# A change to a kernel

A Trainium2 kernel in raw Bass. Each change is traced through the code before it is run; then its result is given, and at the end why.

## The inputs

From the reference program:

~~~python
kernel_name = 'mk_decoder_preln_d1_seqx_r8_08f2de'
~~~

The reference program's inputs, by name, type and shape:

~~~text
x: float32 [16, 128, 256]
ctx_2048: float32 [16, 128, 256]
L0_attn_wq: float32 [256, 256]
L0_attn_bq: float32 [256]
L0_attn_wk: float32 [256, 256]
L0_attn_bk: float32 [256]
L0_attn_wv: float32 [256, 256]
L0_attn_bv: float32 [256]
L0_attn_wo: float32 [256, 256]
L0_attn_bo: float32 [256]
L0_xattn_Wq: float32 [128, 128]
L0_xattn_bq: float32 [128]
L0_xattn_Wk: float32 [128, 128]
L0_xattn_bk: float32 [128]
L0_xattn_Wv: float32 [128, 128]
L0_xattn_bv: float32 [128]
L0_xattn_Wo: float32 [128, 128]
L0_xattn_bo: float32 [128]
L0_ffn_Wr: float32 [32, 256]
L0_ffn_br: float32 [32]
L0_ffn_W1: float32 [32, 128, 256]
L0_ffn_W2: float32 [32, 256, 128]
L0_ffn_Ws1: float32 [256, 256]
L0_ffn_Ws2: float32 [256, 256]
~~~

## The kernel

This version passes the check below. Parts that the changes do not touch are left out, as marked.

~~~python
from contextlib import ExitStack
import concourse.bass as bass
from concourse import mybir
F32 = mybir.dt.float32
F32R = mybir.dt.float32r
BF16 = mybir.dt.bfloat16
ALU = mybir.AluOpType
ACT = mybir.ActivationFunctionType
AX = mybir.AxisListType
P = 128
EPS = 1e-5
ROUTED_SCALE = 2.5
FIRST, LAST = 4, 16
STAGES = ("SA", "SB", "X1", "X2", "R")
SLOTS = """
p1 0, ln3a, ln1a
x2c 0, p1 1, ln3b, ln1b
x2c 1, p1 2, x3T
x2c 2, x2c 3, p1 3, xT
x2c 4, mT, logits
x2c 5, x1c 0, xpv 0, qk
x2c 6, x1c 1, gates 0
# ... lines 23 to 36 left out
SCRIPT = [s.strip() for line in SLOTS.strip().splitlines() for s in line.split(",")]
SCORES, EXPS = ("p1", "x1c"), ("p2", "x2c")
STAGE_OF = {"p1": "SB", "p2": "SB", "mT": "SB", "pv": "SB", "norm": "SB", "attnT": "SB", "wo": "SB", "ln2a": "SB",
# ... lines 40 to 42 left out
def decoder_layer(nc, x, ctx_in, wqkv, qk_bias, v_bias, wo, bo, xw, xqk_bias, xv_bias, xbo, wr, br, experts, eye,
                  out, gates_dram):
    B, T, D = x.shape
    H = 16
    HD = D // H
    XH = T // H
    E = wr.shape[2]
    NE = experts.shape[0]
    SCALE = float(D) ** -0.5
    XSCALE = float(T) ** -0.5
    NX = D // P
    assert T == P and D == 2 * P and 3 * 2 * HD == 96 and 3 * 4 * XH == 96 and NE % 2 == 0
    class Turn:
        def __init__(self, pair, parity):
            self.it = pair * 2 + parity
            self.pair = pair
            self.parity = parity
        def batch(self, stage, back=0):
            return self.it - (STAGES.index(stage) + back)
        def side(self, stage):
            return (self.parity + STAGES.index(stage)) % 2
        def earlier_on_side(self, stage):
            return self.pair + (self.parity - STAGES.index(stage)) // 2
        def has(self, stage):
            return not isinstance(self.it, int) or 0 <= self.batch(stage) < B
        def steps(self):
            for s in SCRIPT:
                name, _, n = s.partition(" ")
                if self.has(STAGE_OF[name]):
                    yield name, int(n or 0)
    def turns(eng):
        for it in range(FIRST):
            yield Turn(it // 2, it % 2)
        with eng.Fori(FIRST // 2, LAST // 2) as pair:
            yield Turn(pair, 0)
            yield Turn(pair, 1)
        for it in range(LAST, B + len(STAGES) - 1):
            yield Turn(it // 2, it % 2)
    def ring(turn, kinds, step, n):
        def each(it):
            return sum(1 for s in SCRIPT if s.split()[0] in kinds and 0 <= it - STAGES.index(STAGE_OF[s.split()[0]]) < B)
        if isinstance(turn.it, int):
            before = sum(each(it) for it in range(turn.it))
        else:
            before = (turn.it - FIRST) * each(FIRST) + sum(each(it) for it in range(FIRST))
        within = [s for s in turn.steps() if s[0] in kinds].index((step, n))
        return within % 2, before + within + 1
    with ExitStack() as stack:
        def sb(name, shape, dt=F32):
            return stack.enter_context(nc.sbuf_tensor(name, shape, dt))
        def sem(name):
            return stack.enter_context(nc.semaphore(name))
# ... lines 95 to 112 left out
        xn = [sb(f"xn{i}", [P, D]) for i in range(3)]
        exponents = sb("exponents", [P, E + 1])
        xnT = sb("xnT", [P, 2, T])
        qk_full = sb("qk_full", [P, 4, T])
        qk_hi = sb("qk_hi", [P, 4, T])
        qk_lo = sb("qk_lo", [P, 4, T])
        Q3 = [sb(f"Q3_{i}", [98, 8, 2, T]) for i in range(2)]
        K3 = [sb(f"K3_{i}", [98, 8, T]) for i in range(2)]
        V1 = [sb(f"V1_{i}", [P, H, 32]) for i in range(2)]
        negmax = sb("negmax", [P, H])
        max_hi = sb("max_hi", [H, T])
        max_lo = sb("max_lo", [H, T])
        probs = sb("probs", [P, H, T])
        pv_sb = sb("pv_sb", [P, 4, T])
        rsum = sb("rsum", [P, H])
        attn = sb("attn", [P, D])
        attnT = sb("attnT", [P, 2, T])
        x_bo = sb("x_bo", [P, D])
        xqk_full = sb("xqk_full", [P, 2, D])
        xqk_hi = sb("xqk_hi", [P, 2, D])
        xqk_lo = sb("xqk_lo", [P, 2, D])
        XQ3 = [sb(f"XQ3_{i}", [98, 4, 4, D]) for i in range(2)]
        XK3 = [sb(f"XK3_{i}", [98, 4, D]) for i in range(2)]
        XV1 = [sb(f"XV1_{i}", [P, NX, H, 32]) for i in range(2)]
        xnegmax = sb("xnegmax", [P, NX, H])
        xmax_hi = sb("xmax_hi", [H, D])
        xmax_lo = sb("xmax_lo", [H, D])
        xprobs = sb("xprobs", [P, NX, H, D])
        xpv_sb = sb("xpv_sb", [P, 4, D])
# ... lines 142 to 145 left out
        x3T = sb("x3T", [P, 2, B * T])
# ... lines 147 to 165 left out
        inv_total = sb("inv_total", [P, 1])
        gates = sb("gates", [P, E])
        root_gates = sb("root_gates", [P, E])
        gatesT = sb("gatesT", [E, T])
        w_sb = [sb(f"w_sb{i}", [P, 4, P]) for i in range(2)]
        groot = [probs[:, 8 * i:8 * i + 8, :].rearrange("p (a h) t -> p a (h t)", a=2) for i in range(2)]
        act1 = [xprobs[:, 0, 2 * i:2 * i + 2, :].rearrange("p a t -> p (a t)") for i in range(4)]
        act2 = [xprobs[:, 1, 2 * i:2 * i + 2, :].rearrange("p a t -> p (a t)") for i in range(4)]
        zeros = sb("zeros", [P, 512], BF16)
        ones = sb("ones", [64, (NE - E) * B * T // 64])
        bank = [stack.enter_context(nc.psum_tensor(f"bank{i}", [P, 512], F32)) for i in range(8)]
        score_ring, exp_ring, pv_bank, A, Bk = bank[0:2], bank[2:4], bank[4:6], bank[6], bank[7]
        loaded_w, loaded_x, loaded_ctx = sem("loaded_w"), sem("loaded_x"), [sem("loaded_ctx0"), sem("loaded_ctx1")]
        cleared, consts_set, pool_consts = sem("cleared"), sem("consts_set"), sem("pool_consts")
# ... lines 180 to 185 left out
        exps_in, exps_done = sem("exps_in"), sem("exps_done")
# ... lines 187 to 191 left out
        pv_in, pv_copied, norm_in = sem("pv_in"), sem("pv_copied"), sem("norm_in")
# ... lines 193 to 198 left out
        xpv_in = sem("xpv_in")
# ... lines 200 to 202 left out
        x3T_in, x3T_now_done, x3T_kept = sem("x3T_in"), sem("x3T_now_done"), sem("x3T_kept")
        logits_in, logits_done, neg_exp_done = sem("logits_in"), sem("logits_done"), sem("neg_exp_done")
        gate_steps = sem("gate_steps")
        root_done, gT_in, gatesT_done, gates_stored = sem("root_done"), sem("gT_in"), sem("gatesT_done"), sem("gates_stored")
        GATE_STEPS = 19
        GATE_PARTS = (0, 4, 8, 11, 14, 16)
        ones_stored = sem("ones_stored")
        passed = sem("passed")
        w_loaded = [sem("w_loaded0"), sem("w_loaded1")]
        groot_loaded = [sem("groot_loaded0"), sem("groot_loaded1")]
        hidden_in, act1_done, act2_done, expert_added = sem("hidden_in"), sem("act1_done"), sem("act2_done"), sem("expert_added")
        half_in, half_added, out_stored = sem("half_in"), sem("half_added"), sem("out_stored")
        def after(eng, s, batch, n=1, k=0, by=1):
            if isinstance(batch, int) and batch < 0:
                return
            eng.wait_ge(s, (batch * n + k + 1) * by)
        def after_alone(eng, s, batch, n=1, k=0, by=1):
            if isinstance(batch, int):
                after(eng, s, batch, n, k, by)
            else:
                after(eng, s, batch, n, k, by)
                eng.sem_inc(passed, 1)
        A_USES = [("x3T", x3T_now_done, 1, 0), ("xT", xnT_done, 1, 0), ("v", v_done, 1, 0),
                  ("norm", attn_done, 1, 0), ("wo", x1_done, 1, 0), ("xnorm0", xattn_done, 2, 0), ("gT", gatesT_done, 1, 0),
                  ("xattnT", xattnT_done, 1, 0), ("xv", xv_done, 1, 0)]
        B_USES = [("mT", max_lo_done, 1, 0), ("logits", logits_done, 1, 0), ("qk", qk_full_done, 1, 0),
# ... lines 229 to 232 left out
        def bank_free(eng, turn, uses, name):
            at = [u[0] for u in uses].index(name)
            order = [(u, 0) for u in reversed(uses[:at])] + [(u, 1) for u in reversed(uses)]
            for (use, s, n, k), back in order:
                b = turn.batch(STAGE_OF[use.rstrip("01")], back)
                if not isinstance(b, int) or 0 <= b < B:
                    after(eng, s, b, n, k)
                    return
        block = stack.enter_context(nc.Block())
        @block.sync
        def _(sp):
            for dst, src in ((xres[:, 0, :], x[0]), (eye_sb[:], eye)):
                sp.dma_start(dst, src).then_inc(loaded_x, 16)
            for dst, src in ((wqkv_sb[:], wqkv), (qkb_sb[:], qk_bias), (vb_sb[:], v_bias), (wo_sb[:], wo), (bo_sb[:], bo),
                             (xw_sb[:], xw), (xqkb_sb[:], xqk_bias), (xvb_sb[:], xv_bias), (xbo_sb[:], xbo), (wr_sb[:], wr),
                             (br_sb[:], br), (xres[:, 1:B, :], x[1:B].rearrange("b t d -> t b d"))):
                sp.dma_start(dst, src).then_inc(loaded_w, 16)
            for i in range(2):
                sp.dma_start(ctx_sb[i][:], ctx_in[i]).then_inc(loaded_ctx[i], 16)
            sp.wait_ge(consts_set, 1)
            for turn in turns(sp):
                for name, n in turn.steps():
                    b, side = turn.batch(STAGE_OF[name]), turn.side(STAGE_OF[name])
                    if name == "qk":
                        after_alone(sp, qk_hi_done, b)
                        after_alone(sp, qk_lo_done, b)
                        after_alone(sp, pv_in, b - 2)
                        for c, qs in enumerate((qk_hi, qk_hi, qk_lo)):
                            for odd in range(2):
                                r = 32 * c + 16 * odd
                                sp.dma_start(Q3[side][r:r + 16, :, odd, :], qs[:, odd, :]).then_inc(q_placed, 16)
                    elif name == "xqk":
                        after_alone(sp, xqk_hi_done, b)
                        after_alone(sp, xqk_lo_done, b)
                        after_alone(sp, xpv_in, b - 2, 4, 3)
                        for c, qs in enumerate((xqk_hi, xqk_hi, xqk_lo)):
                            for hh in range(4):
                                r = 32 * c + 8 * hh
                                sp.dma_start(XQ3[side][r:r + 8, :, hh, :],
                                             qs[32 * hh:32 * hh + 32, 0, :]).then_inc(xq_placed, 16)
                    elif name == "xv" and not (isinstance(b, int) and b + 2 >= B):
                        after_alone(sp, xv_in, b)
                        sp.dma_start(ctx_sb[side][:], ctx_in[b + 2]).then_inc(loaded_ctx[side], 16)
                    elif name == "gT":
                        after_alone(sp, gatesT_done, b)
                        sp.dma_start(gates_dram[0:E, bass.ds(b * T, T)], gatesT[:]).then_inc(gates_stored, 16)
            sp.wait_ge(gates_stored, B * 16)
            sp.wait_ge(ones_stored, 16)
            def load(j, half, it):
                for side in range(2):
                    if not (isinstance(it, int) and it == 0):
                        sp.wait_ge(expert_added, it * 4 - 2 + 2 * side)
                    sp.dma_start(w_sb[side][:], experts[j * 2 + side]).then_inc(w_loaded[side], 16)
                    row = gates_dram[bass.ds(j * 2 + side, 1), 1024 * half:1024 * half + 1024]
                    sp.dma_start(probs[:, 8 * side:8 * side + 8, :].rearrange("p h t -> p (h t)"),
                                 row.to_broadcast([P, 1024])).then_inc(groot_loaded[side], 16)
            load(0, 0, 0)
            with sp.Fori(1, NE // 2) as j:
                load(j, 0, j)
            with sp.Fori(0, NE // 2) as j:
                load(j, 1, j + NE // 2)
            for half in range(2):
                for t in range(8):
                    i = 8 * half + t
                    sp.wait_ge(half_added, i + 1)
                    sp.dma_start(out[i], xres[:, i, :]).then_inc(out_stored, 16)
            sp.wait_ge(out_stored, 16 * B)
        @block.gpsimd
        def _(pool):
            nc.gpsimd.memset(exponents[:, 0:E], 0.5)
            nc.gpsimd.memset(exponents[:, E:E + 1], -0.5)
            nc.gpsimd.memset(ones[:], 1.0).then_inc(pool_consts, 1)
            pool.wait_ge(pool_consts, 1)
            pool.dma_start(gates_dram[E:NE, :].rearrange("e (a t) -> (e a) t", a=64 // (NE - E)), ones[:]).then_inc(ones_stored, 16)
            for turn in turns(pool):
                for name, n in turn.steps():
                    b, side = turn.batch(STAGE_OF[name]), turn.side(STAGE_OF[name])
                    if name in ("ln1a", "ln2a", "ln3a"):
                        i = int(name[2]) - 1
                        after_alone(pool, mv_done[i], b)
                        nc.gpsimd.tensor_scalar(var_eps[i][:], mean_var[i][:, 1:2], EPS, None, ALU.add).then_inc(ve_done[i], 1)
                        after(pool, ve_done[i], b)
                        nc.gpsimd.tensor_tensor(rstd[i][:], var_eps[i][:], exponents[:, E:E + 1],
                                                ALU.pow).then_inc(rstd_done[i], 1)
                    elif name == "qk":
                        after(pool, qk_hi_done, b)
                        after(pool, q_placed, b - 1, 6, 5, 16)
                        after(pool, k_placed, b - 1, 6, 5, 16)
                        nc.gpsimd.tensor_tensor(qk_lo[:].bitcast(F32R), qk_full[:], qk_hi[:], ALU.subtract).then_inc(qk_lo_done, 1)
                        after_alone(pool, qk_lo_done, b)
                        after_alone(pool, pv_in, b - 2)
                        for c, ks in enumerate((qk_hi, qk_lo, qk_hi)):
                            for odd in range(2):
                                r = 32 * c + 16 * odd
                                pool.dma_start(K3[side][r:r + 16, :, :], ks[:, 2 + odd, :]).then_inc(k_placed, 16)
                    elif name == "p2" and n == 0:
                        if isinstance(b, int):
                            pool.wait_ge(loaded_w, 12 * 16)
                        after(pool, x1_done, b - 1)
                        nc.gpsimd.tensor_tensor(x_bo[:], xres[:, b, :], bo_sb[:], ALU.add).then_inc(x_bo_done, 1)
                    elif name == "xqk":
                        after(pool, xqk_hi_done, b)
                        after(pool, xq_placed, b - 1, 12, 11, 16)
                        after(pool, xk_placed, b - 1, 3, 2, 16)
                        nc.gpsimd.tensor_tensor(xqk_lo[:].bitcast(F32R), xqk_full[:], xqk_hi[:],
                                                ALU.subtract).then_inc(xqk_lo_done, 1)
                        after_alone(pool, xqk_lo_done, b)
                        after_alone(pool, xpv_in, b - 2, 4, 3)
                        for c, ks in enumerate((xqk_hi, xqk_lo, xqk_hi)):
                            pool.dma_start(XK3[side][32 * c:32 * c + 32, :, :], ks[:, 1, :]).then_inc(xk_placed, 16)
                    elif name == "x3T":
                        after(pool, x3T_now_done, b)
                        nc.gpsimd.tensor_copy(x3T[:, :, bass.ds(b * T, T)], x3T_now[:]).then_inc(x3T_kept, 1)
                    elif name == "gates" and n == 5:
                        after(pool, gate_steps, b, GATE_STEPS, GATE_STEPS - 1)
                        after(pool, gT_in, b - 1)
                        nc.gpsimd.tensor_tensor(root_gates[:], gates[:], exponents[:, 0:E], ALU.pow).then_inc(root_done, 1)
        @block.scalar
        def _(act):
            nc.scalar.preload_act_table(ACT.Exp)
            for turn in turns(act):
                for name, n in turn.steps():
                    b, side = turn.batch(STAGE_OF[name]), turn.side(STAGE_OF[name])
                    if name == "xT":
                        after(act, xT_in, b)
                        after(act, v_in, b - 1)
                        nc.scalar.copy(xnT[:], A[:, 0:2 * T].rearrange("p (c t) -> p c t", c=2)).then_inc(xnT_done, 1)
                    elif name == "qk":
                        after(act, qk_full_done, b)
                        after(act, qk_lo_done, b - 1)
                        after(act, q_placed, b - 1, 6, 5, 16)
                        after(act, k_placed, b - 1, 6, 5, 16)
                        nc.scalar.copy(qk_hi[:].bitcast(F32R), qk_full[:]).then_inc(qk_hi_done, 1)
                    elif name == "v":
                        after(act, v_in, b)
                        after(act, pv_in, b - 2)
                        act.wait_ge(consts_set, 1)
                        nc.scalar.copy(V1[side][:, :, 0:HD], A[:, 0:D].rearrange("p (h d) -> p h d", h=H)).then_inc(v_done, 1)
                    elif name == "mT":
                        after(act, mT_in, b)
                        after(act, max_placed, b - 1, 2, 1, 16)
                        nc.scalar.copy(max_hi[:].bitcast(F32R), Bk[0:H, 0:T]).then_inc(max_hi_done, 1)
                        after(act, max_hi_done, b)
                        act.dma_start(Q3[side][96:97], max_hi[:]).then_inc(max_placed, 16)
                        after(act, max_lo_done, b)
                        act.dma_start(Q3[side][97:98], max_lo[:]).then_inc(max_placed, 16)
                    elif name == "p2":
                        slot, k = ring(turn, EXPS, name, n)
# ... lines 381 to 409 left out
                    elif name == "xmT":
                        after(act, xmT_in, b)
                        after(act, xmax_placed, b - 1, 2, 1, 16)
                        nc.scalar.copy(xmax_hi[:].bitcast(F32R), Bk[0:H, 0:D]).then_inc(xmax_hi_done, 1)
                        after(act, xmax_hi_done, b)
                        act.dma_start(XQ3[side][96:97], xmax_hi[:]).then_inc(xmax_placed, 16)
                        after(act, xmax_lo_done, b)
                        act.dma_start(XQ3[side][97:98], xmax_lo[:]).then_inc(xmax_placed, 16)
                    elif name == "xattnT":
                        after(act, xattnT_in, b)
# ... lines 420 to 426 left out
                    elif name == "x3T":
                        after(act, x3T_in, b)
                        after(act, x3T_kept, b - 1)
                        after(act, logits_in, b - 1)
                        nc.scalar.copy(x3T_now[:], A[:, 0:2 * T].rearrange("p (c t) -> p c t", c=2)).then_inc(x3T_now_done, 1)
                    elif name == "logits":
                        after(act, logits_done, b)
                        nc.scalar.activation(neg_exp[:], logits[:], ACT.Exp, scale=-1.0).then_inc(neg_exp_done, 1)
                    elif name == "gT":
                        after(act, gT_in, b)
                        after(act, gates_stored, b - 1, 1, 0, 16)
                        nc.scalar.copy(gatesT[:], A[0:E, 0:T]).then_inc(gatesT_done, 1)
            def squares(it):
                for u in range(4):
                    act.wait_ge(act1_done, it * 4 + u + 1)
                    if not (isinstance(it, int) and it == 0):
                        act.wait_ge(expert_added, it * 4 + u - 3)
                    nc.scalar.activation(act2[u], act1[u], ACT.Square).then_inc(act2_done, 1)
            squares(0)
            with act.Fori(1, NE) as it:
                squares(it)
        @block.vector
        def _(dve):
            nc.vector.memset(zeros[:], 0.0)
            for i in range(2):
                nc.vector.memset(Q3[i][:], 0.0)
# ... lines 453 to 466 left out
            def norm_stats(i, b):
                after_alone(dve, st_done[i], b - 1)
                nc.vector.bn_stats(stats[i][:], xres[:, b, :]).then_inc(st_done[i], 1)
                after_alone(dve, st_done[i], b)
                nc.vector.bn_aggr(mean_var[i][:], stats[i][:]).then_inc(mv_done[i], 1)
            def norm_rows(i, b):
                after(dve, rstd_done[i], b)
                nc.vector.tensor_scalar(xn[i][:], xres[:, b, :], mean_var[i][:, 0:1], rstd[i][:], ALU.subtract,
                                        ALU.mult).then_inc(xn_done[i], 1)
            def choose_experts(b, part):
                taken = [GATE_PARTS[part]]
                def step(ins, alone=False):
                    taken[0] += 1
                    ins.then_inc(gate_steps, 1)
                    (after_alone if alone else after)(dve, gate_steps, b, GATE_STEPS, taken[0] - 1)
                if part == 0:
                    after(dve, neg_exp_done, b)
                    step(nc.vector.tensor_scalar(one_plus[:], neg_exp[:], 1.0, None, ALU.add))
                    step(nc.vector.reciprocal(sig[:], one_plus[:]))
                    sg = sig[:].rearrange("p (g a c) -> p g a c", g=8, a=2)
                    nc.vector.tensor_tensor(pair_max[:], sg[:, :, :, 0], sg[:, :, :, 1], ALU.max).then_inc(gate_steps, 1)
                    nc.vector.tensor_tensor(pair_min[:], sg[:, :, :, 0], sg[:, :, :, 1], ALU.min).then_inc(gate_steps, 1)
                    taken[0] += 2
                elif part == 1:
                    after(dve, gate_steps, b, GATE_STEPS, 3)
                    nc.vector.tensor_tensor(top1[:], pair_max[:, :, 0], pair_max[:, :, 1], ALU.max).then_inc(gate_steps, 1)
                    nc.vector.tensor_tensor(top2a[:], pair_max[:, :, 0], pair_max[:, :, 1], ALU.min).then_inc(gate_steps, 1)
                    taken[0] += 2
                    step(nc.vector.tensor_tensor(top2b[:], pair_min[:, :, 0], pair_min[:, :, 1], ALU.max))
                    nc.vector.tensor_tensor(top2[:], top2a[:], top2b[:], ALU.max).then_inc(gate_steps, 1)
                    taken[0] += 1
                elif part == 2:
                    after(dve, gate_steps, b, GATE_STEPS, 7)
                    step(nc.vector.tensor_tensor(group_w[:, 4:12], top1[:], top2[:], ALU.add), alone=True)
                    step(nc.vector.max(top_groups[:], group_w[:]), alone=True)
                    nc.vector.match_replace(groups_marked[:], top_groups[:], group_w[:], -1.0).then_inc(gate_steps, 1)
                    taken[0] += 1
                elif part == 3:
                    after(dve, gate_steps, b, GATE_STEPS, 10)
                    step(nc.vector.scalar_tensor_tensor(
                        out=masked[:, 2:2 + E].rearrange("p (g a) -> p g a", g=8),
                        in0=groups_marked[:, 4:12].unsqueeze(2).to_broadcast([P, 8, 4]), scalar=-1.0,
                        in1=sig[:].rearrange("p (g a) -> p g a", g=8), op0=ALU.is_equal, op1=ALU.mult), alone=True)
                    step(nc.vector.max(top_experts[:], masked[:]), alone=True)
                    nc.vector.match_replace(experts_marked[:], top_experts[:], masked[:], -1.0).then_inc(gate_steps, 1)
                    taken[0] += 1
                elif part == 4:
                    after(dve, gate_steps, b, GATE_STEPS, 13)
                    step(nc.vector.scalar_tensor_tensor(out=chosen[:], in0=experts_marked[:, 2:2 + E], scalar=-1.0,
                                                        in1=sig[:], op0=ALU.is_equal, op1=ALU.mult))
                    nc.vector.tensor_reduce(total[:], chosen[:], AX.X, ALU.add).then_inc(gate_steps, 1)
                    taken[0] += 1
                else:
                    after(dve, gate_steps, b, GATE_STEPS, 15)
                    step(nc.vector.tensor_scalar(total_eps[:], total[:], 1e-20, None, ALU.add))
                    step(nc.vector.reciprocal(inv_total[:], total_eps[:]))
                    after(dve, root_done, b - 1)
                    nc.vector.tensor_scalar(gates[:], chosen[:], inv_total[:], ROUTED_SCALE, ALU.mult,
                                            ALU.mult).then_inc(gate_steps, 1)
                    taken[0] += 1
                assert taken[0] == (GATE_PARTS + (GATE_STEPS,))[part + 1]
# ... lines 528 to 611 left out
                    elif name == "logits":
                        after(dve, logits_in, b)
                        after(dve, neg_exp_done, b - 1)
                        nc.vector.tensor_tensor(logits[:], Bk[:, 0:E], br_sb[:], ALU.add).then_inc(logits_done, 1)
                    elif name == "gates":
                        choose_experts(b, n)
            def gated_relus(it):
                for u in range(4):
                    side, blk = u // 2, u % 2
                    if blk == 0:
                        dve.wait_ge(groot_loaded[side], (it + 1) * 16)
                    dve.wait_ge(hidden_in, it * 4 + u + 1)
                    if not (isinstance(it, int) and it == 0):
                        dve.wait_ge(act2_done, it * 4 + u - 3)
                    nc.vector.scalar_tensor_tensor(out=act1[u], in0=bank[4 + u][:], scalar=0.0, in1=groot[side][:, blk, :],
                                                   op0=ALU.max, op1=ALU.mult).then_inc(act1_done, 1)
            def add_half(half):
                dve.wait_ge(half_in, half + 1)
                for t in range(8):
                    nc.vector.tensor_tensor(xres[:, 8 * half + t, :], bank[t // 2][:, (t % 2) * D:(t % 2 + 1) * D],
                                            xres[:, 8 * half + t, :], ALU.add).then_inc(half_added, 1)
            gated_relus(0)
            with dve.Fori(1, NE // 2) as it:
                gated_relus(it)
            add_half(0)
            with dve.Fori(NE // 2, NE) as it:
                gated_relus(it)
            add_half(1)
        @block.tensor
        def _(pe):
            def r(ap):
                return ap.bitcast(F32R)
            def ring_slot(turn, kinds, name, n, read):
                slot, k = ring(turn, kinds, name, n)
                if not isinstance(k, int) or k > 2:
                    pe.wait_ge(read, k - 2)
                return slot
# ... lines 649 to 651 left out
            for turn in turns(pe):
                for name, n in turn.steps():
# ... lines 654 to 664 left out
                    elif name == "p2":
                        if n == 0:
                            after(pe, max_placed, b, 2, 1, 16)
                        slot = ring_slot(turn, EXPS, name, n, exps_done)
                        for i in range(2):
                            g = 2 * n + i
                            mm = pe.matmul(exp_ring[slot][:, i * 2 * T:(i + 1) * 2 * T], r(K3[side][:, g, :]),
                                           r(Q3[side][:, g, :, :]), start=True, stop=True)
                        mm.then_inc(exps_in, 1)
                    elif name == "x1c":
                        if n == 0:
                            after(pe, xq_placed, b, 12, 11, 16)
                            after(pe, xk_placed, b, 3, 2, 16)
                        slot = ring_slot(turn, SCORES, name, n, scores_max)
# ... lines 679 to 682 left out
                        mm.then_inc(scores_in, 1)
                    elif name == "x2c":
                        if n == 0:
                            after(pe, xmax_placed, b, 2, 1, 16)
                        g, kt, pair = n // 4, n // 2 % 2, n % 2
                        slot = ring_slot(turn, EXPS, name, n, exps_done)
                        pe.matmul(exp_ring[slot][:], r(XK3[side][:, g, kt * P:(kt + 1) * P]),
                                  r(XQ3[side][:, g, 2 * pair:2 * pair + 2, :]), start=True, stop=True).then_inc(exps_in, 1)
                    elif name == "xT":
                        after(pe, xn_done[0], b)
                        bank_free(pe, turn, A_USES, "xT")
                        for c in range(2):
                            mm = pe.transpose(A[:, c * T:(c + 1) * T], xn[0][:, c * P:(c + 1) * P], eye_sb[:])
                        mm.then_inc(xT_in, 1)
# ... lines 697 to 791 left out
                    elif name == "y":
                        after(pe, xattnT_done, b)
                        bank_free(pe, turn, B_USES, "y")
                        pe.matmul(Bk[:, 0:D], xw_sb[:, 3, :], xattnT[:], start=True, stop=True).then_inc(y_in, 1)
                    elif name == "x3T":
                        after(pe, xn_done[2], b)
# ... lines 798 to 812 left out
            pe.wait_ge(gatesT_done, B)
            pe.wait_ge(x3T_kept, B)
            def clear_half(half):
                if half:
                    pe.wait_ge(half_added, 8 * half)
                for i in range(4):
                    pe.matmul(bank[i][:], zeros[:, 0:P], zeros[:], start=True, stop=False, skip_group_check=True)
            def expert_pair(it, half):
                def hidden(u):
                    side, blk = u // 2, u % 2
                    if blk == 0:
                        pe.wait_ge(w_loaded[side], (it + 1) * 16)
                    if not (isinstance(it, int) and it == 0):
                        pe.wait_ge(act1_done, it * 4 + u - 3)
                    at = 1024 * half + 512 * blk
                    for c in range(2):
                        mm = pe.matmul(bank[4 + u][:], w_sb[side][:, c, :], x3T[:, c, at:at + 512], start=(c == 0), stop=(c == 1))
                    mm.then_inc(hidden_in, 1)
                def output(u):
                    side, blk = u // 2, u % 2
                    pe.wait_ge(act2_done, it * 4 + u + 1)
                    for t in range(4):
                        tile = 4 * blk + t
                        mm = pe.matmul(bank[tile // 2][:, (tile % 2) * D:(tile % 2 + 1) * D], act2[u][:, t * P:(t + 1) * P],
                                       w_sb[side][:, 2:4, :], start=False, stop=False, skip_group_check=True)
                    mm.then_inc(expert_added, 1)
                hidden(0)
                hidden(1)
                output(0)
                hidden(2)
                output(1)
                hidden(3)
                output(2)
                output(3)
            def close_half():
                for i in range(4):
                    mm = pe.matmul(bank[i][:], zeros[:, 0:P], zeros[:], start=False, stop=True, skip_group_check=True)
                mm.then_inc(half_in, 1)
            clear_half(0)
            expert_pair(0, 0)
            with pe.Fori(1, NE // 2) as it:
                expert_pair(it, 0)
            close_half()
            clear_half(1)
            with pe.Fori(NE // 2, NE) as it:
                expert_pair(it, 1)
            close_half()
def kernel(**inputs):
    import numpy as np
    import concourse.bacc as bacc
    from concourse.bass_utils import run_bass_kernel_spmd
    def f(name):
        return np.asarray(inputs[name])
    rows = np.arange(P)
    order = [(2 * (rows % 8) + odd) * 16 + rows // 8 for odd in range(2)]
    wq, wk, wv = f("L0_attn_wq"), f("L0_attn_wk"), f("L0_attn_wv")
    bq, bk = f("L0_attn_bq"), f("L0_attn_bk")
    cols = [wq[:, order[0]], wq[:, order[1]], wk[:, order[0]], wk[:, order[1]], wv[:, 0:P], wv[:, P:2 * P]]
    wqkv = np.stack(cols, axis=1).reshape(2, P, 6, P).transpose(1, 0, 2, 3)
    qk_bias = np.stack([bq[order[0]], bq[order[1]], bk[order[0]], bk[order[1]]], axis=1)
    xorder = (4 * (rows % 4) + rows // 32) * 8 + rows // 4 % 8
    xw = np.stack([f("L0_xattn_Wq")[xorder].T, f("L0_xattn_Wk")[xorder].T, f("L0_xattn_Wv").T, f("L0_xattn_Wo").T], axis=1)
    xqk_bias = np.stack([f("L0_xattn_bq")[xorder], f("L0_xattn_bk")[xorder]], axis=1)
    W1 = np.concatenate([f("L0_ffn_W1"), f("L0_ffn_Ws1").reshape(2, P, 256)])
    W2 = np.concatenate([f("L0_ffn_W2"), f("L0_ffn_Ws2").reshape(256, 2, P).transpose(1, 0, 2)])
    w1 = W1.transpose(0, 2, 1).reshape(-1, 2, P, P).transpose(0, 2, 1, 3)
    w2 = W2.transpose(0, 2, 1).reshape(-1, P, 2, P)
    arrays = {
        "x": f("x"), "ctx_in": f("ctx_2048"), "wqkv": wqkv, "qk_bias": qk_bias,
        "v_bias": f("L0_attn_bv").reshape(2, P).T,
        "wo": f("L0_attn_wo").reshape(2, P, 256).transpose(1, 0, 2),
        "bo": np.broadcast_to(f("L0_attn_bo"), (P, 256)),
        "xw": xw, "xqk_bias": xqk_bias, "xv_bias": f("L0_xattn_bv")[:, None], "xbo": f("L0_xattn_bo")[:, None],
        "wr": f("L0_ffn_Wr").T.reshape(2, P, -1).transpose(1, 0, 2),
        "br": np.broadcast_to(f("L0_ffn_br"), (P, 32)),
        "experts": np.concatenate([w1, w2], axis=2), "eye": np.eye(P, dtype=np.float32),
    }
    arrays = {k: np.ascontiguousarray(v) for k, v in arrays.items()}
    nc = bacc.Bacc("TRN2", target_bir_lowering=False, num_devices=1)
    args = [nc.dram_tensor(k, v.shape, mybir.dt.from_np(v.dtype), kind="ExternalInput").ap() for k, v in arrays.items()]
    out = nc.dram_tensor("out", (16, P, 256), F32, kind="ExternalOutput").ap()
    gates_dram = nc.dram_tensor("gates_dram", (34, 16 * P), F32, kind="Internal").ap()
    decoder_layer(nc, *args, out, gates_dram)
    r = run_bass_kernel_spmd(nc, [arrays], core_ids=[0])
    return r.results[0]["out"]
~~~

## The check

Each version is built for the chip and then run in the instruction-level simulator with its race detector on. The run must end, and the outputs must be finite and agree with the reference within bounds. A version can fail by a data race, a semaphore race, a deadlock, NaN or inf, wrong values, a read of memory that it has not written, or a refusal by the build. The simulator fills memory that was never written with NaN and refuses most reads of bytes that still belong to an earlier tile.

## Change 1, to the kernel above

~~~diff
--- before.py
+++ after.py
@@ -116,8 +116,8 @@
         qk_full = sb("qk_full", [P, 4, T])
         qk_hi = sb("qk_hi", [P, 4, T])
         qk_lo = sb("qk_lo", [P, 4, T])
-        Q3 = [sb(f"Q3_{i}", [98, 8, 2, T]) for i in range(2)]
-        K3 = [sb(f"K3_{i}", [98, 8, T]) for i in range(2)]
+        Q3 = [sb(f"Q3_{i}", [P, 8, 2, T]) for i in range(2)]
+        K3 = [sb(f"K3_{i}", [P, 8, T]) for i in range(2)]
         V1 = [sb(f"V1_{i}", [P, H, 32]) for i in range(2)]
         negmax = sb("negmax", [P, H])
         max_hi = sb("max_hi", [H, T])
@@ -131,8 +131,8 @@
         xqk_full = sb("xqk_full", [P, 2, D])
         xqk_hi = sb("xqk_hi", [P, 2, D])
         xqk_lo = sb("xqk_lo", [P, 2, D])
-        XQ3 = [sb(f"XQ3_{i}", [98, 4, 4, D]) for i in range(2)]
-        XK3 = [sb(f"XK3_{i}", [98, 4, D]) for i in range(2)]
+        XQ3 = [sb(f"XQ3_{i}", [P, 4, 4, D]) for i in range(2)]
+        XK3 = [sb(f"XK3_{i}", [P, 4, D]) for i in range(2)]
         XV1 = [sb(f"XV1_{i}", [P, NX, H, 32]) for i in range(2)]
         xnegmax = sb("xnegmax", [P, NX, H])
         xmax_hi = sb("xmax_hi", [H, D])
@@ -169,8 +169,11 @@
         gatesT = sb("gatesT", [E, T])
         w_sb = [sb(f"w_sb{i}", [P, 4, P]) for i in range(2)]
         groot = [probs[:, 8 * i:8 * i + 8, :].rearrange("p (a h) t -> p a (h t)", a=2) for i in range(2)]
-        act1 = [xprobs[:, 0, 2 * i:2 * i + 2, :].rearrange("p a t -> p (a t)") for i in range(4)]
-        act2 = [xprobs[:, 1, 2 * i:2 * i + 2, :].rearrange("p a t -> p (a t)") for i in range(4)]
+        act1, act2 = [[xprobs[:, k, 2 * i:2 * i + 2, :].rearrange("p a t -> p (a t)") for i in range(4)] for k in range(2)]
+        act2_hi = [K3[i // 2][:, i % 2 * 4:i % 2 * 4 + 4, :].rearrange("p a t -> p (a t)") for i in range(4)]
+        act2_lo = [XK3[i // 2][:, i % 2 * 2:i % 2 * 2 + 2, :].rearrange("p a t -> p (a t)") for i in range(4)]
+        w_hi, w_lo = [[Q3[i][:, 2 * k:2 * k + 2].rearrange("p a b t -> p (a b) t") for i in range(2)] for k in range(2)]
+        x3_hi, x3_lo = [XQ3[i][:].rearrange("p a b d -> p (a b d)").rearrange("p (c t) -> p c t", c=2) for i in range(2)]
         zeros = sb("zeros", [P, 512], BF16)
         ones = sb("ones", [64, (NE - E) * B * T // 64])
         bank = [stack.enter_context(nc.psum_tensor(f"bank{i}", [P, 512], F32)) for i in range(8)]
@@ -210,7 +213,11 @@
         passed = sem("passed")
         w_loaded = [sem("w_loaded0"), sem("w_loaded1")]
         groot_loaded = [sem("groot_loaded0"), sem("groot_loaded1")]
+        w1_hi_done, w2_hi_done = sem("w1_hi_done"), sem("w2_hi_done")
+        w1_split, w2_split = sem("w1_split"), sem("w2_split")
+        x3_hi_done, x3_split = sem("x3_hi_done"), sem("x3_split")
         hidden_in, act1_done, act2_done, expert_added = sem("hidden_in"), sem("act1_done"), sem("act2_done"), sem("expert_added")
+        act2_split = sem("act2_split")
         half_in, half_added, out_stored = sem("half_in"), sem("half_added"), sem("out_stored")
         def after(eng, s, batch, n=1, k=0, by=1):
             if isinstance(batch, int) and batch < 0:
@@ -276,13 +283,21 @@
                     elif name == "gT":
                         after_alone(sp, gatesT_done, b)
                         sp.dma_start(gates_dram[0:E, bass.ds(b * T, T)], gatesT[:]).then_inc(gates_stored, 16)
-            sp.wait_ge(gates_stored, B * 16)
-            sp.wait_ge(ones_stored, 16)
             def load(j, half, it):
                 for side in range(2):
                     if not (isinstance(it, int) and it == 0):
-                        sp.wait_ge(expert_added, it * 4 - 2 + 2 * side)
+                        sp.wait_ge(w2_split, it * 2 - 1 + side)
+                        sp.sem_inc(passed, 1)
                     sp.dma_start(w_sb[side][:], experts[j * 2 + side]).then_inc(w_loaded[side], 16)
+                for side in range(2):
+                    if isinstance(it, int) and it == 0:
+                        if side == 0:
+                            sp.wait_ge(gates_stored, B * 16)
+                            sp.wait_ge(ones_stored, 16)
+                            sp.wait_ge(pv_in, B)
+                    else:
+                        sp.wait_ge(act1_done, it * 4 - 2 + 2 * side)
+                        sp.sem_inc(passed, 1)
                     row = gates_dram[bass.ds(j * 2 + side, 1), 1024 * half:1024 * half + 1024]
                     sp.dma_start(probs[:, 8 * side:8 * side + 8, :].rearrange("p h t -> p (h t)"),
                                  row.to_broadcast([P, 1024])).then_inc(groot_loaded[side], 16)
@@ -347,6 +362,24 @@
                         after(pool, gate_steps, b, GATE_STEPS, GATE_STEPS - 1)
                         after(pool, gT_in, b - 1)
                         nc.gpsimd.tensor_tensor(root_gates[:], gates[:], exponents[:, 0:E], ALU.pow).then_inc(root_done, 1)
+            pool.wait_ge(pv_in, B)
+            def split(it):
+                for side in range(2):
+                    first = isinstance(it, int) and it == 0
+                    e = 2 * it + side
+                    for w, (hi_done, split_done) in enumerate(((w1_hi_done, w1_split), (w2_hi_done, w2_split))):
+                        at = slice(2 * w, 2 * w + 2)
+                        if w == 0:
+                            pool.wait_ge(w_loaded[side], (it + 1) * 16)
+                        if not first:
+                            pool.wait_ge((hidden_in, expert_added)[w], 4 * it - 2 + 2 * side)
+                        nc.gpsimd.tensor_copy(w_hi[side][:, at].bitcast(F32R), w_sb[side][:, at]).then_inc(hi_done, 1)
+                        pool.wait_ge(hi_done, e + 1)
+                        nc.gpsimd.tensor_tensor(w_lo[side][:, at].bitcast(F32R), w_sb[side][:, at], w_hi[side][:, at],
+                                                ALU.subtract).then_inc(split_done, 1)
+            split(0)
+            with pool.Fori(1, NE) as it:
+                split(it)
         @block.scalar
         def _(act):
             nc.scalar.preload_act_table(ACT.Exp)
@@ -436,13 +469,24 @@
                         after(act, gT_in, b)
                         after(act, gates_stored, b - 1, 1, 0, 16)
                         nc.scalar.copy(gatesT[:], A[0:E, 0:T]).then_inc(gatesT_done, 1)
+            def split_input(block):
+                if block == 0:
+                    act.wait_ge(x3T_kept, B)
+                    act.wait_ge(xpv_in, 4 * B)
+                at = slice(block * 512, block * 512 + 512)
+                nc.scalar.copy(x3_hi[:, :, at].bitcast(F32R), x3T[:, :, at]).then_inc(x3_hi_done, 1)
             def squares(it):
                 for u in range(4):
                     act.wait_ge(act1_done, it * 4 + u + 1)
                     if not (isinstance(it, int) and it == 0):
                         act.wait_ge(expert_added, it * 4 + u - 3)
+                    nc.scalar.activation(act2_hi[u].bitcast(F32R), act1[u], ACT.Square)
                     nc.scalar.activation(act2[u], act1[u], ACT.Square).then_inc(act2_done, 1)
+            for block in range(2):
+                split_input(block)
             squares(0)
+            for block in range(2, 4):
+                split_input(block)
             with act.Fori(1, NE) as it:
                 squares(it)
         @block.vector
@@ -615,27 +659,47 @@
                         nc.vector.tensor_tensor(logits[:], Bk[:, 0:E], br_sb[:], ALU.add).then_inc(logits_done, 1)
                     elif name == "gates":
                         choose_experts(b, n)
-            def gated_relus(it):
+            def split_input(block):
+                at = slice(block * 512, block * 512 + 512)
+                dve.wait_ge(x3_hi_done, block + 1)
+                nc.vector.tensor_tensor(x3_lo[:, :, at].bitcast(F32R), x3T[:, :, at], x3_hi[:, :, at], ALU.subtract)\
+                  .then_inc(x3_split, 1)
+            def gated_relu(it, u):
+                side, blk = u // 2, u % 2
+                if blk == 0:
+                    dve.wait_ge(groot_loaded[side], (it + 1) * 16)
+                dve.wait_ge(hidden_in, it * 4 + u + 1)
+                if not (isinstance(it, int) and it == 0):
+                    dve.wait_ge(act2_done, it * 4 + u - 3)
+                nc.vector.scalar_tensor_tensor(out=act1[u], in0=bank[4 + u][:], scalar=0.0, in1=groot[side][:, blk, :],
+                                               op0=ALU.max, op1=ALU.mult).then_inc(act1_done, 1)
+            def elementwise(it, more=True):
                 for u in range(4):
-                    side, blk = u // 2, u % 2
-                    if blk == 0:
-                        dve.wait_ge(groot_loaded[side], (it + 1) * 16)
-                    dve.wait_ge(hidden_in, it * 4 + u + 1)
+                    if u < 3:
+                        gated_relu(it, u + 1)
+                    elif more:
+                        gated_relu(it + 1, 0)
+                    dve.wait_ge(act2_done, it * 4 + u + 1)
                     if not (isinstance(it, int) and it == 0):
-                        dve.wait_ge(act2_done, it * 4 + u - 3)
-                    nc.vector.scalar_tensor_tensor(out=act1[u], in0=bank[4 + u][:], scalar=0.0, in1=groot[side][:, blk, :],
-                                                   op0=ALU.max, op1=ALU.mult).then_inc(act1_done, 1)
+                        dve.wait_ge(expert_added, it * 4 + u - 3)
+                    nc.vector.tensor_tensor(act2_lo[u].bitcast(F32R), act2[u], act2_hi[u], ALU.subtract).then_inc(act2_split, 1)
             def add_half(half):
                 dve.wait_ge(half_in, half + 1)
                 for t in range(8):
                     nc.vector.tensor_tensor(xres[:, 8 * half + t, :], bank[t // 2][:, (t % 2) * D:(t % 2 + 1) * D],
                                             xres[:, 8 * half + t, :], ALU.add).then_inc(half_added, 1)
-            gated_relus(0)
+            for block in range(2):
+                split_input(block)
+            gated_relu(0, 0)
+            elementwise(0)
+            for block in range(2, 4):
+                split_input(block)
             with dve.Fori(1, NE // 2) as it:
-                gated_relus(it)
+                elementwise(it)
             add_half(0)
-            with dve.Fori(NE // 2, NE) as it:
-                gated_relus(it)
+            with dve.Fori(NE // 2, NE - 1) as it:
+                elementwise(it)
+            elementwise(NE - 1, more=False)
             add_half(1)
         @block.tensor
         def _(pe):
@@ -817,45 +881,55 @@
                     pe.wait_ge(half_added, 8 * half)
                 for i in range(4):
                     pe.matmul(bank[i][:], zeros[:, 0:P], zeros[:], start=True, stop=False, skip_group_check=True)
-            def expert_pair(it, half):
-                def hidden(u):
-                    side, blk = u // 2, u % 2
-                    if blk == 0:
-                        pe.wait_ge(w_loaded[side], (it + 1) * 16)
-                    if not (isinstance(it, int) and it == 0):
-                        pe.wait_ge(act1_done, it * 4 + u - 3)
-                    at = 1024 * half + 512 * blk
-                    for c in range(2):
-                        mm = pe.matmul(bank[4 + u][:], w_sb[side][:, c, :], x3T[:, c, at:at + 512], start=(c == 0), stop=(c == 1))
-                    mm.then_inc(hidden_in, 1)
-                def output(u):
-                    side, blk = u // 2, u % 2
-                    pe.wait_ge(act2_done, it * 4 + u + 1)
-                    for t in range(4):
-                        tile = 4 * blk + t
-                        mm = pe.matmul(bank[tile // 2][:, (tile % 2) * D:(tile % 2 + 1) * D], act2[u][:, t * P:(t + 1) * P],
-                                       w_sb[side][:, 2:4, :], start=False, stop=False, skip_group_check=True)
-                    mm.then_inc(expert_added, 1)
-                hidden(0)
-                hidden(1)
-                output(0)
-                hidden(2)
-                output(1)
-                hidden(3)
-                output(2)
-                output(3)
+            def hidden(it, u, half):
+                side, blk = u // 2, u % 2
+                if blk == 0:
+                    pe.wait_ge(w1_split, it * 2 + side + 1)
+                if not (isinstance(it, int) and it == 0):
+                    pe.wait_ge(act1_done, it * 4 + u - 3)
+                elif side == 0:
+                    pe.wait_ge(x3_split, blk + 1)
+                at = 1024 * half + 512 * blk
+                parts = [(w, xs, c) for w, xs in ((w_hi, x3_hi), (w_hi, x3_lo), (w_lo, x3_hi)) for c in range(2)]
+                for i, (w, xs, c) in enumerate(parts):
+                    mm = pe.matmul(bank[4 + u][:], r(w[side][:, c, :]), r(xs[:, c, at:at + 512]), start=(i == 0),
+                                   stop=(i == len(parts) - 1))
+                mm.then_inc(hidden_in, 1)
+            def output(it, u):
+                side, blk = u // 2, u % 2
+                if blk == 0:
+                    pe.wait_ge(w2_split, it * 2 + side + 1)
+                pe.wait_ge(act2_split, it * 4 + u + 1)
+                for t in range(4):
+                    tile = 4 * blk + t
+                    for a, w in ((act2_hi, w_hi), (act2_hi, w_lo), (act2_lo, w_hi)):
+                        mm = pe.matmul(bank[tile // 2][:, (tile % 2) * D:(tile % 2 + 1) * D], r(a[u][:, t * P:(t + 1) * P]),
+                                       r(w[side][:, 2:4, :]), start=False, stop=False, skip_group_check=True)
+                mm.then_inc(expert_added, 1)
+            def expert_pair(it, half, next_half):
+                for u in range(4):
+                    if u < 2:
+                        hidden(it, u + 2, half)
+                    elif next_half is not None:
+                        hidden(it + 1, u - 2, next_half)
+                    output(it, u)
             def close_half():
                 for i in range(4):
                     mm = pe.matmul(bank[i][:], zeros[:, 0:P], zeros[:], start=False, stop=True, skip_group_check=True)
                 mm.then_inc(half_in, 1)
             clear_half(0)
-            expert_pair(0, 0)
-            with pe.Fori(1, NE // 2) as it:
-                expert_pair(it, 0)
+            hidden(0, 0, 0)
+            hidden(0, 1, 0)
+            expert_pair(0, 0, 0)
+            with pe.Fori(1, NE // 2 - 1) as it:
+                expert_pair(it, 0, 0)
+            pe.wait_ge(x3_split, 4)
+            expert_pair(NE // 2 - 1, 0, 1)
             close_half()
             clear_half(1)
-            with pe.Fori(NE // 2, NE) as it:
-                expert_pair(it, 1)
+            with pe.Fori(NE // 2, NE - 1) as it:
+                expert_pair(it, 1, 1)
+            expert_pair(NE - 1, 1, None)
             close_half()
 def kernel(**inputs):
     import numpy as np
~~~

### Trace

1. Hunks in order.
   - `Q3`, `K3`, `XQ3`, `XK3` go from 98 to 128 partitions.
   - New views: `act2_hi` on K3, `act2_lo` on XK3, `w_hi`/`w_lo` on Q3, `x3_hi`/`x3_lo` on XQ3[0] and XQ3[1].
   - Eight semaphores are added around splits of weights, x3 and act2.
   - SP `load` waits on `w2_split` and `act1_done` instead of `expert_added`.
   - Pool gets `split`.
   - ACT gets `split_input` and a second Square.
   - DVE gets `split_input`, `gated_relu` and `elementwise`.
   - PE gets three-term F32R matmuls and a pipeline running two hidden blocks ahead.

2. Space and shapes. Reserved bytes cover all 128 partitions whatever the row count, so 98 to P costs nothing. `K3[..][:, 4:8, :]` is 4*128 = 512 columns. `XK3[..][:, 2:4, :]` is 2*256 = 512. `Q3[i][:, 0:2]` is 2*2*128, viewed as 4x128; `w_lo` takes `2:4`, which is disjoint. XQ3 holds 4*4*256 = 4096 = 2*2048 columns, matching B*T = 2048.

3. Do the widened tensors alter the older matmuls? `r(K3[side][:, g, :])` and `r(Q3[side][:, g, :, :])` now contract 128 rows, and the `x2c` operands do likewise. Rows 98 to 127 of Q3 are zero by `nc.vector.memset(Q3[i][:], 0.0)`. For K3, XQ3 and XK3 the printed DMAs write rows 0 to 95, plus rows 96 and 97 for XQ3. The constants for the rest lie in left-out lines 453 to 466. If they fill only rows 96:98 of K3, its upper rows stay NaN and zero times NaN is NaN; if they fill `[:]`, finite times zero adds nothing. The printed lines do not decide it.

4. First overwrite of Q3 by Pool. `pool.wait_ge(pv_in, B)`: pv_in rises once per batch, and batch 15's pv matmuls consume exponentials of batch 15's p2 matmuls, so both Q3 sides have been read. DMA writes into Q3 were waited on by PE before p2 through `max_placed` and the q placements. Ordered.

5. First overwrite of XQ3. ACT waits `x3T_kept >= B` and `xpv_in >= 4 * B`. The 4,3 arguments elsewhere give four increments per batch, so all x2c reads are over. DVE writes XQ3[1] only after `x3_hi_done`, which inherits both waits. K3 and XK3 are first overwritten after `act1_done` and `act2_done`, themselves after `hidden_in` and thus after PE's attention work.

6. Pool split values. Trip it=1, side 0: w_loaded[0] >= 32, hidden_in >= 2 (hidden(0,0) and (0,1), the readers of w_hi[0][:, 0:2]), then expert_added >= 2 for the 2:4 half. Side 1 gives 4 and 4. Last trip it=33: 130 and 132, matching trip 32's readers. `hi_done >= e + 1` orders the subtraction behind the copy. All operands are SBUF, legal for Pool.

7. SP reload of w_sb. load(1): w2_split >= 1 for side 0 and >= 2 for side 1. Split e=0 gives 1 and e=1 gives 2, and w1's reads come earlier on each Q7 core. load(33) needs 65 and 66, which are e=64 and e=65. Each semaphore has one DMA in flight, because Pool waited on the previous one. The groot reload waits act1_done >= 4*it-2 or 4*it, the last gated relu reading that side. The first groot load waits gates, ones and pv_in, so probs is free.

8. Is act2_hi published? Its Square has no increment, but the following Square on ACT has one. The Trainium skill's PSUM page states ScalarE is strict FIFO with updates firing on completion, so `act2_done` covers both. Overwriting act2[u] waits expert_added >= 4*it+u-3. That output first waited `act2_split` for the same block, so DVE's read had finished. act1[u] is rewritten behind act2_done >= 4*it+u-3. act2_lo[u] also waits the expert_added of the previous output.

9. PE/DVE start. DVE splits blocks 0 and 1, so hidden(0,0) sees x3_split >= 1 and hidden(0,1) sees >= 2. DVE does relu(0,0), relu(0,1), lo(0,0), relu(0,2), lo(0,1), relu(0,3), lo(0,2), relu(1,0), lo(0,3). PE does hidden 0,1,2, out 0, hidden 3, out 1, hidden(1,0), out 2, hidden(1,1), out 3. relu(0,3) needs hidden 3, which needs lo(0,0), already issued. relu(1,0) needs hidden_in 5, after out(0,1), which needs lo(0,1), earlier. hidden(1,0) needs w1_split 3, which needs w2_split 1 for the reload and Pool's hidden_in 2. No cycle there.

10. Could SP's side-by-side order close a cycle? relu(it,0) needs groot behind w2_split >= 2*it, so split it-1 side 1, so expert_added >= 4*(it-1). That is output(it-2,3), needing lo(it-2,3), which DVE issues in elementwise(it-2), before relu(it,0) in elementwise(it-1). PE issues it before hidden(it,0). For it=17: w2_split 34, expert_added 64, lo(15,3). Open chain, no loop.

11. Half boundary. PE runs 0, the loop 1..15, waits x3_split 4, then pair 16 with hidden(17,0) and (17,1) at columns 1024 and 1536, blocks 2 and 3. ACT splits those after squares(0) and DVE after elementwise(0), so they arrive. DVE has done relu(17,0) inside elementwise(16), then add_half(0). PE's close_half needs only lo(16,3), already issued. clear_half(1) waits half_added 8, so no accumulator bank is shared while DVE reads. Ends: PE 17..32 and 33; DVE 17..32 and 33 with more=False; ACT and Pool 1..33.

12. PSUM banks 4 to 7. A rewrite of bank 4+u waits act1_done >= 4*it+u-3, the relu that read it. First use follows gatesT_done B, which covers logits as well. Hidden starts with i == 0 and stops at the sixth term. Outputs use start=False onto banks zeroed by the clear matmul.

13. Values. hi*hi + hi*lo + lo*hi drops only lo*lo, and each hi and lo is written through an F32R view, as a rounded operand should be. Error stays small.

14. Weighing. The new schedule, counts and overwrites all close. What remains is step 3: rows 98 to 127 of K3, XQ3 and XK3 in the attention matmuls, decided by unseen memsets. If these cover only some rows, NaN appears first. The printed whole-tensor memset of Q3 suggests, without proving, the same form for the others. The riskiest new access is Pool's write into Q3, closed by `pool.wait_ge(pv_in, B)`. The forecast is a pass, with NaN as the main alternative.

Verdict before the run: it passes the check (chance of passing: 73 in 100).

### Result

The version read memory that it had not written, or went out of bounds.

~~~text
RuntimeError: Attempt to read data for sbuf tensor K3_0 (id: 43) accessed memory that's partially uninitialized
~~~

## Trying a fix

Step 3 found this fault: `K3_0` is `K3[0]`, and its "partially uninitialized" bytes are likely rows 98 to 127, read by `p2`. The `x2c` operands take the same widened `[:]`. Slicing these matmuls to `0:98` restores the contraction and keeps the tensors at `P` rows.

~~~diff
--- before.py
+++ after.py
@@ -733,6 +733,6 @@
                         for i in range(2):
                             g = 2 * n + i
-                            mm = pe.matmul(exp_ring[slot][:, i * 2 * T:(i + 1) * 2 * T], r(K3[side][:, g, :]),
-                                           r(Q3[side][:, g, :, :]), start=True, stop=True)
+                            mm = pe.matmul(exp_ring[slot][:, i * 2 * T:(i + 1) * 2 * T], r(K3[side][0:98, g, :]),
+                                           r(Q3[side][0:98, g, :, :]), start=True, stop=True)
                         mm.then_inc(exps_in, 1)
                     elif name == "x1c":
@@ -751,6 +751,6 @@
                         g, kt, pair = n // 4, n // 2 % 2, n % 2
                         slot = ring_slot(turn, EXPS, name, n, exps_done)
-                        pe.matmul(exp_ring[slot][:], r(XK3[side][:, g, kt * P:(kt + 1) * P]),
-                                  r(XQ3[side][:, g, 2 * pair:2 * pair + 2, :]), start=True, stop=True).then_inc(exps_in, 1)
+                        pe.matmul(exp_ring[slot][:], r(XK3[side][0:98, g, kt * P:(kt + 1) * P]),
+                                  r(XQ3[side][0:98, g, 2 * pair:2 * pair + 2, :]), start=True, stop=True).then_inc(exps_in, 1)
                     elif name == "xT":
                         after(pe, xn_done[0], b)
~~~

Both exponent matmuls again read the 98 rows that they read in the passing kernel, so no unwritten row enters them. The left-out `p1` and `x1c` matmuls run before the maxima are placed and so likely stop at row 96. The expert views are written on all 128 partitions before use. No count or space changes. The remaining risk is a later fault in the expert schedule that this early error hid; its waits recount cleanly, so a pass is likely. Chance of passing: 86 in 100.

The patched version passed the check.

The pass confirms that bounding the `p2` and `x2c` operands at row 98 cures the fault; the patched version was not run on a chip. Since `p2` reads rows 0 to 97 of `K3` without complaint, the unwritten bytes that it read lay in rows 98 to 127; the lines that initialize `K3` are left out. The patch gives up nothing of the change: the wide tensors and the expert schedule stay. The message names only `K3_0`, and the `x2c` slice was not tested alone, so the runs do not show that it was needed. That `p1` and `x1c` stop at row 96 is a guess at left-out lines, though the pass shows that they needed no edit.

## Why change 1 failed

The deciding rule comes from the check: a version can fail by a read of memory that it has not written. Before the change the shape itself kept these operands legal, because `[:, g, :]` of a 98-row tensor ends at row 97. With `P` rows the same text contracts 128.

A chip could compute wrong scores. Q3's upper rows are zeroed by `nc.vector.memset(Q3[i][:], 0.0)`, so finite leftovers in K3 would add zero, but a leftover NaN or infinity times zero gives NaN in the scores. The printed writes of XQ3 end at row 97 and those of XK3 at row 95; if the left-out lines write no rows from 98 on, even finite leftovers could change the `x2c` product. What SBUF holds there is unknown.

The trace in hindsight. Step 3 asked the right question, and step 14 then took Q3's whole-tensor memset as a hint that K3 had one. No hunk of the diff adds a write to the new rows before `p2`. An initializer left untouched had only to suit a 98-row tensor, and one limited to rows such as `96:98` would not grow with the shape. The need for added coverage should have outweighed the analogy, and the chance of 73 was too high. Steps 3 and 14 also expected the fault to show as NaN, but the check refused the read of the unwritten bytes itself.

Step 8's conclusion held in the check: the patched version keeps the Square into `act2_hi` without an increment, and the wait on the next Square's `act2_done` was accepted. Step 1 miscounts: the diff adds seven semaphores (`w1_hi_done`, `w2_hi_done`, `w1_split`, `w2_split`, `x3_hi_done`, `x3_split`, `act2_split`), not eight.

To carry over. When a tensor gains partitions for a later reuse, find every older `[:, ...]` operand of it and name the writer of each added row before that read, or bound the operand to the old rows; a memset of a sibling tensor is no evidence.
